# Second-layer node work split into own, neighbour and statistics stages, placed at different points of the edge loop, with matching changes to the group-scheduling helpers

A Trainium2 kernel in raw Bass, reviewed for correctness before it was run.

## The reference

~~~python
import numpy as np
import jax
import jax.numpy as jnp
def _softmax(x, axis=-1):
    return jax.nn.softmax(x, axis=axis)
def _gelu(x):
    return jax.nn.gelu(x, approximate=True)
def _silu(x):
    return jax.nn.silu(x)
def _sigmoid(x):
    return jax.nn.sigmoid(x)
def _layernorm(x, axis=-1, eps=1e-05):
    m = jnp.mean(x, axis=axis, keepdims=True)
    v = jnp.var(x, axis=axis, keepdims=True)
    return (x - m) / jnp.sqrt(v + eps)
def _scatter_add(tgt, idx, src, axis=0):
    return tgt.at[idx].add(src)
def _segment_sum(src, seg, n):
    return jax.ops.segment_sum(src, seg, n)
kernel_name = 'mk_gnn_preln_d2_gnn_r8_723199'
def setup_inputs(seed: int=0):
    np.random.seed(seed)
    _w = jnp.asarray
    def _rec_inputs():
        import jax
        import jax.numpy as jnp
        _gk = jax.random.key(seed)
        x = -0.0001006 + 1 * jax.random.normal(jax.random.fold_in(_gk, 1), (12500, 96), jnp.float32)
        src = jax.random.randint(jax.random.fold_in(_gk, 2), (200000,), 0, 12500, jnp.int32)
        dst = jax.random.randint(jax.random.fold_in(_gk, 3), (200000,), 0, 12500, jnp.int32)
        _o = jnp.argsort(dst, stable=True)
        src = src[_o]
        dst = dst[_o]
        edge_attr_96 = 5.93493e-05 + 1.00006 * jax.random.normal(jax.random.fold_in(_gk, 11), (200000, 96), jnp.float32)
        return (x, src, dst, edge_attr_96)
    x, src, dst, edge_attr_96 = _rec_inputs()
    def _L0_gnn_setup():
        import jax, jax.numpy as jnp
        import numpy as np
        N_NODES = 6250
        N_EDGES = 100000
        IN_DIM = 96
        NUM_HEADS = 8
        HEAD_DIM = IN_DIM // NUM_HEADS
        key = jax.random.key(seed)
        ks = jax.random.split(key, 11)
        s = 1.0 / np.sqrt(IN_DIM)
        return {'x': jax.random.normal(ks[0], (N_NODES, IN_DIM), dtype=jnp.float32), 'edge_index': jax.random.randint(ks[1], (2, N_EDGES), 0, N_NODES, dtype=jnp.int64), 'edge_attr': jax.random.normal(ks[2], (N_EDGES, IN_DIM), dtype=jnp.float32), 'Wq': jax.random.normal(ks[3], (IN_DIM, IN_DIM), dtype=jnp.float32) * s, 'bq': jax.random.normal(ks[4], (IN_DIM,), dtype=jnp.float32) * s, 'Wk': jax.random.normal(ks[5], (IN_DIM, IN_DIM), dtype=jnp.float32) * s, 'bk': jax.random.normal(ks[6], (IN_DIM,), dtype=jnp.float32) * s, 'We': jax.random.normal(ks[7], (IN_DIM, IN_DIM), dtype=jnp.float32) * s, 'be': jax.random.normal(ks[8], (IN_DIM,), dtype=jnp.float32) * s, 'Wv': jax.random.normal(ks[9], (IN_DIM, IN_DIM), dtype=jnp.float32) * s, 'bv': jax.random.normal(ks[10], (IN_DIM,), dtype=jnp.float32) * s}
    _L0_gnn_all = _L0_gnn_setup()
    _L0_gnn_in = {k: v for k, v in _L0_gnn_all.items() if k in ('Wq', 'bq', 'Wk', 'bk', 'We', 'be', 'Wv', 'bv')}
    del _L0_gnn_all
    def _L1_gnn_setup():
        import jax, jax.numpy as jnp
        import numpy as np
        BN_EPS = 1e-05
        key = jax.random.key(seed)
        ks = jax.random.split(key, 5)
        N, E, D = (6250, 100000, 96)
        x = jax.random.normal(ks[0], (N, D), dtype=jnp.float32)
        edge_index = jax.random.randint(ks[1], (2, E), 0, N, dtype=jnp.int64)
        Wl = jax.random.normal(ks[2], (D, D), dtype=jnp.float32) / np.sqrt(D)
        bl = jnp.zeros((D,), dtype=jnp.float32)
        Wr = jax.random.normal(ks[3], (D, D), dtype=jnp.float32) / np.sqrt(D)
        gamma = jnp.ones((D,), dtype=jnp.float32)
        beta = jnp.zeros((D,), dtype=jnp.float32)
        return {'x': x, 'edge_index': edge_index, 'Wl': Wl, 'bl': bl, 'Wr': Wr, 'gamma': gamma, 'beta': beta}
    _L1_gnn_all = _L1_gnn_setup()
    _L1_gnn_in = {k: v for k, v in _L1_gnn_all.items() if k in ('Wl', 'bl', 'Wr', 'gamma', 'beta')}
    del _L1_gnn_all
    return {'x': x, 'src': src, 'dst': dst, 'edge_attr_96': edge_attr_96, 'L0_gnn_Wq': _L0_gnn_in['Wq'], 'L0_gnn_bq': _L0_gnn_in['bq'], 'L0_gnn_Wk': _L0_gnn_in['Wk'], 'L0_gnn_bk': _L0_gnn_in['bk'], 'L0_gnn_We': _L0_gnn_in['We'], 'L0_gnn_be': _L0_gnn_in['be'], 'L0_gnn_Wv': _L0_gnn_in['Wv'], 'L0_gnn_bv': _L0_gnn_in['bv'], 'L1_gnn_Wl': _L1_gnn_in['Wl'], 'L1_gnn_bl': _L1_gnn_in['bl'], 'L1_gnn_Wr': _L1_gnn_in['Wr'], 'L1_gnn_gamma': _L1_gnn_in['gamma'], 'L1_gnn_beta': _L1_gnn_in['beta']}
def reference(x, src, dst, edge_attr_96, L0_gnn_Wq, L0_gnn_bq, L0_gnn_Wk, L0_gnn_bk, L0_gnn_We, L0_gnn_be, L0_gnn_Wv, L0_gnn_bv, L1_gnn_Wl, L1_gnn_bl, L1_gnn_Wr, L1_gnn_gamma, L1_gnn_beta):
    import jax
    import jax.numpy as jnp
    def _L0_gnn_ref(x, edge_index, edge_attr, Wq, bq, Wk, bk, We, be, Wv, bv):
        import jax, jax.numpy as jnp
        import numpy as np
        N_NODES = 6250
        N_EDGES = 100000
        IN_DIM = 96
        NUM_HEADS = 8
        HEAD_DIM = IN_DIM // NUM_HEADS
        N = x.shape[0]
        H, D = (NUM_HEADS, HEAD_DIM)
        Q_h = (x @ Wq + bq).reshape(N, H, D)
        K_h = (x @ Wk + bk).reshape(N, H, D)
        V_h = (x @ Wv + bv).reshape(N, H, D)
        E = (edge_attr @ We + be).reshape(-1, H, D)
        src_idx = edge_index[0]
        dst_idx = edge_index[1]
        src = K_h[src_idx]
        dest = Q_h[dst_idx]
        score = src * dest / jnp.sqrt(jnp.asarray(D, x.dtype))
        score = score * E
        score = jnp.exp(jnp.clip(score.sum(-1, keepdims=True), -5.0, 5.0))
        msg = V_h[src_idx] * score
        wV = jax.ops.segment_sum(msg, dst_idx, num_segments=N)
        Z = jax.ops.segment_sum(score, dst_idx, num_segments=N)
        h_out = wV / (Z + 1e-06)
        return h_out.reshape(N, H * D)
    def _L1_gnn_ref(x, edge_index, Wl, bl, Wr, gamma, beta):
        import jax, jax.numpy as jnp
        import numpy as np
        BN_EPS = 1e-05
        N = x.shape[0]
        src, dst = (edge_index[0], edge_index[1])
        msg_sum = jax.ops.segment_sum(x[src], dst, num_segments=N)
        deg = jax.ops.segment_sum(jnp.ones_like(src, dtype=x.dtype), dst, num_segments=N)
        neigh_mean = msg_sum / jnp.maximum(deg, 1.0)[:, None]
        h = jnp.einsum('nd,od->no', neigh_mean, Wl) + bl + jnp.einsum('nd,od->no', x, Wr)
        mu = h.mean(axis=0)
        var = h.var(axis=0)
        h = (h - mu) * jax.lax.rsqrt(var + BN_EPS) * gamma + beta
        return jax.nn.relu(h)
    edge_index = jnp.stack([src, dst])
    h = jnp.maximum(_layernorm(x, axis=-1), 0.0)
    x = x + _L0_gnn_ref(h, edge_index, edge_attr_96, L0_gnn_Wq, L0_gnn_bq, L0_gnn_Wk, L0_gnn_bk, L0_gnn_We, L0_gnn_be, L0_gnn_Wv, L0_gnn_bv)
    h = jnp.maximum(_layernorm(x, axis=-1), 0.0)
    x = x + _L1_gnn_ref(h, edge_index, L1_gnn_Wl, L1_gnn_bl, L1_gnn_Wr, L1_gnn_gamma, L1_gnn_beta)
    return x
_drawn_inputs = setup_inputs
def setup_inputs(seed=0):
    import zlib
    import numpy as np
    out = dict(_drawn_inputs(seed))
    spreads = {'L1_gnn_bl': (0.0, 0.8), 'L1_gnn_gamma': (1.0, 0.2), 'L1_gnn_beta': (0.0, 0.1)}
    factors = {'L0_gnn_bq': 5.029, 'L0_gnn_bk': 4.815, 'L0_gnn_be': 7.062}
    for name, (base, spread) in spreads.items():
        noise = np.random.default_rng([zlib.crc32(name.encode()), seed]).standard_normal(out[name].shape)
        drawn = base * np.exp(spread * noise) if base else spread * noise
        out[name] = jnp.asarray(drawn.astype(out[name].dtype))
    for name, factor in factors.items():
        out[name] = (out[name] * factor).astype(out[name].dtype)
    return out
~~~

## The kernel before

This version passed the check below.

Parts that the change does not touch are left out, as marked.

~~~python
from contextlib import ExitStack
import concourse.bass as bass
from concourse import mybir
F32 = mybir.dt.float32
BF16 = mybir.dt.bfloat16
I32 = mybir.dt.int32
I16 = mybir.dt.int16
ALU = mybir.AluOpType
ACT = mybir.ActivationFunctionType
AX_X = mybir.AxisListType.X
P = 128
HEADS = 8
PARTS = 3
WIN = P // PARTS
ROWS_W = WIN * PARTS
TILES = 4
ROWS = P * TILES
RING = 4
EPS = 1e-5
Z_EPS = 1e-6
CLIP = 5.0
ROUND = 1.5 * 2.0 ** 23
def graph_attention_then_sage_kernel(nc, x, src, dst, edge_attr_t, Wq, bq, Wk, bk, We, be, Wv, bv,
                                     Wl, bl, Wr, gamma, beta, out):
    N, D = x.shape
    E = src.shape[0]
    DH = D // HEADS
    KV = 2 * D
    KVQ = 3 * D
    MSG = D + HEADS
    NB = -(-(-(-E // ROWS)) // RING) * RING
    RINGS = NB // RING
    G = -(-N // ROWS)
    NT = G * TILES
    NPAD = G * ROWS
    FULL = N // P
    REST = N - FULL * P
    USED = -(-N // P)
    LASTB = NB - RING
    STRIDE = (RINGS - 2) // (G - 1)
    BPG = STRIDE * RING
    LATE = RING - 1
    QCH = NB // 4
    WHOLE = E // ROWS
# ... lines 45 to 54 left out
    kv_tab = nc.dram_tensor("kv_tab", [NPAD, KV], F32, kind="Internal").ap()
    q_tab = nc.dram_tensor("q_tab", [NPAD * PARTS, D], BF16, kind="Internal").ap()
    rel_tab = nc.dram_tensor("rel_tab", [NB, ROWS], I16, kind="Internal").ap()
    h1_tab = nc.dram_tensor("h1_tab", [NPAD, D], F32, kind="Internal").ap()
# ... lines 59 to 62 left out
    with ExitStack() as ctx:
        def sb(name, shape, dt=F32):
            return ctx.enter_context(nc.sbuf_tensor(name, shape, dt))
        def sem(name):
            return ctx.enter_context(nc.semaphore(name))
# ... lines 68 to 136 left out
        psum = ctx.enter_context(nc.psum_tensor("psum", [P, 8, 512], F32))
# ... lines 138 to 203 left out
        s_msq_step = sem("s_msq_step")
        s_mstd = sem("s_mstd")
        s_mrstd = sem("s_mrstd")
        s_h1 = sem("s_h1")
        s_h1st = sem("s_h1st")
        s_acc0 = sem("s_acc0")
        s_sel1 = sem("s_sel1")
        s_agg1 = sem("s_agg1")
        s_acc1 = sem("s_acc1")
        s_pass1 = sem("s_pass1")
        s_zero_ps = sem("s_zero_ps")
        s_own_ld = sem("s_own_ld")
        s_own_ps = sem("s_own_ps")
        s_own_t = sem("s_own_t")
        s_fst = sem("s_fst")
        s_lin = sem("s_lin")
        s_deg_step = sem("s_deg_step")
        s_neigh = sem("s_neigh")
        s_hh = sem("s_hh")
        s_first = sem("s_first")
        s_first_step = sem("s_first_step")
        s_hc = sem("s_hc")
        s_fsq = sem("s_fsq")
        s_stat = sem("s_stat")
        s_bn_step = sem("s_bn_step")
        s_var = sem("s_var")
        s_bstd = sem("s_bstd")
        s_shift = sem("s_shift")
        s_scaled = sem("s_scaled")
        s_shifted = sem("s_shifted")
        s_o = sem("s_o")
        s_out = sem("s_out")
        CONSTS = 13
        PADDED, IOTAS, IDENTITY, ONE, ONE_ROWS, CLEARED = 1, 4, 6, 9, 13, 14
        X_FIRST, X_LOADS = 3, 4
# ... lines 239 to 241 left out
        def base_of(eng, b, w):
            first = eng.value_load(base_i[0:1, bass.ds(b, 1)], min_val=0, max_val=N - 1)
            node = first + w * WIN
            return (node + (node > N) * (N - node)).with_bounds(min_val=0, max_val=N)
        def orderly(eng):
            eng.wait_ge(s_base, 1)
            return eng.value_load(orderly_i[0:1, 0:1], min_val=0, max_val=1)
        def edge_steps(eng, w, step, in_order=None, midway=(), behind=()):
            def one(b, k, j):
                step(b, k, w * NB + b, w * RINGS + j,
                     isinstance(b, int) and b == 0, isinstance(b, int) and b == NB - 1, j)
            def rings(g, i0, i1):
                with eng.Fori(i0, i1) as i:
                    j = i + (g * STRIDE + 1)
                    for k in range(RING):
                        one(j * RING + k, k, j)
            def between(stages, g):
                due = [(late, fn) for late, fn in stages if not (isinstance(g, int) and g < late)]
                if due:
                    with eng.If(in_order == 1):
                        for late, fn in due:
                            fn(g - late)
            def group_rings(g):
                if midway and not (isinstance(g, int) and g == 0):
                    rings(g, 0, STRIDE // 2)
                    between(midway, g)
                    rings(g, STRIDE // 2, STRIDE)
                else:
                    rings(g, 0, STRIDE)
                between(behind, g)
            latest = max([late for late, fn in list(midway) + list(behind)], default=0)
            for k in range(RING):
                one(k, k, 0)
            for g in range(latest):
                group_rings(g)
            with eng.Fori(latest, G - 1) as g:
                group_rings(g)
            between(midway, G - 1)
            for k in range(RING):
                one(LASTB + k, k, RINGS - 1)
        def other_groups(eng, in_order, stages):
            with eng.If(in_order == 0):
                with eng.Fori(0, G - 1) as g:
                    for left, fn in stages:
                        fn(g)
            most = max(left for left, fn in stages)
            first = [fn for left, fn in stages if most and not left]
            for fn in first:
                fn(G - 1)
            if most:
                with eng.If(in_order == 1):
                    for g in range(G - 1 - most, G - 1):
                        for left, fn in stages:
                            if g + left >= G - 1:
                                fn(g)
            for left, fn in stages:
                if fn not in first:
                    fn(G - 1)
        def added(g, turns):
            return turns * NB + 2 if turns is not None else g * BPG + (BPG + LATE + 2)
        def node_stages(eng, *stages):
            depth = max(behind for behind, fn in stages)
            start = max(2, depth + depth % 2)
            rounds = (G - start) // 2
            def apart(s):
                for behind, fn in stages:
                    if 0 <= s - behind < G:
                        fn(s - behind, (s - behind) % 2, (s - behind) // 2)
            for s in range(start):
                apart(s)
            with eng.Fori(0, rounds) as r:
                for s in (start, start + 1):
                    for behind, fn in stages:
                        fn(r * 2 + (s - behind), (s - behind) % 2, r + (s - behind) // 2)
            for s in range(start + 2 * rounds, G + depth):
                apart(s)
        def stores(k):
            return 16 * ((G + 1 - k) // 2 + 1)
        def used_rows(g, t):
            return min(max(N - g * ROWS - t * P, 0), P)
        def is_last(g):
            return isinstance(g, int) and g == G - 1
        def group(g):
            return bass.ds(g * TILES, TILES)
        block = ctx.enter_context(nc.Block())
        @block.sync
        def _(sp):
            for s, count in ((s_e, 2), (s_q, 2), (s_kq, RING), (s_kqe, 2), (s_msg, RING),
                             (s_agg, 2), (s_acc, 2), (s_agg1, RING), (s_acc1, 2), (s_sel1, 2),
                             (s_ht_ps, 2), (s_ht, 2), (s_kvq, 2), (s_kv_out, 2), (s_qrest, 2), (s_qlow, 2),
                             (s_kvst[0], 16), (s_kvst[1], 16), (s_qst[0], 16), (s_qst[1], 16),
                             (s_mt, 1), (s_hout, 1), (s_h1, 1), (s_h1st, 16),
                             (s_own_ps, 1), (s_own_t, 1), (s_lin, 1), (s_hh, 1), (s_stat, 1)):
                sp.sem_inc(s, count)
            sp.dma_start(dst_nat[0:QCH, 0:3, :],
                         dst[0:3 * QCH * ROWS].rearrange("(c q e) -> q c e", c=3, e=ROWS)).then_inc(s_dst_nat, 16)
            sp.dma_start(dst_nat[0:WHOLE - 3 * QCH, 3, :],
                         dst[3 * QCH * ROWS:WHOLE * ROWS].rearrange("(q e) -> q e", e=ROWS)).then_inc(s_dst_nat, 16)
            for b in range(WHOLE, NB):
                sp.dma_start(dst_nat[b - 3 * QCH:b - 3 * QCH + 1, 3, :],
                             edges(dst, b).rearrange("(a e) -> a e", a=1)).then_inc(s_dst_nat, 16)
            tile_rows = lambda t0, t1: x[t0 * P:t1 * P, :].rearrange("(t p) f -> p t f", p=P)
            sp.dma_start(x_sb[:, 0:X_FIRST * TILES, :], tile_rows(0, X_FIRST * TILES)).then_inc(s_x_first, 16)
            row = lambda v: v.rearrange("(a d) -> a d", a=1)
            for to, of in ((wkvq[0:D, KV:KVQ], Wq), (wkvq[D:D + 1, KV:KVQ], row(bq)),
                           (wkvq[0:D, 0:D], Wk), (wkvq[0:D, D:KV], Wv), (wkvq[D:D + 1, 0:D], row(bk)),
                           (wkvq[D:D + 1, D:KV], row(bv)), (wl_in[:, :], Wl), (wr_in[:, :], Wr),
                           (we[0:D, :], We), (we[D:D + 1, :], row(be)),
                           (wr[D:D + 1, :], row(bl)), (gamma_b[:, :], row(gamma).to_broadcast([P, D])),
                           (beta_b[:, :], row(beta).to_broadcast([P, D]))):
                sp.dma_start(to, of).then_inc(s_const, 16)
# ... lines 353 to 368 left out
            with sp.Fori(0, passes(sp)) as w:
                def load(b, k, n, turn, first, last, j):
                    sp.wait_ge(s_kq, n + 1)
                    if not only_repeats(b):
                        sp.dma_start(idx[:, k, :], edges(src, b).rearrange("(p t) -> p t", t=TILES)).then_inc(s_idx[k], 16)
                    sp.wait_ge(s_msg, n + 1)
                    sp.dma_start(ea_t[0:D, k, :], edge_attr_t[:, bass.ds(start_of(b), ROWS)]).then_inc(s_ea[k], 16)
                    if first:
                        sp.wait_ge(s_relst, 16)
                        for i in range(2):
# ... lines 379 to 381 left out
                    sp.dma_start(q_win[:, k, :],
                                 q_tab[bass.ds(base_of(sp, b, w) * PARTS, ROWS_W), :]).then_inc(s_qwin[k], 16)
                edge_steps(sp, w, load)
            turns, in_order = passes(sp), orderly(sp)
            sp.wait_ge(s_msg, turns * NB + RING)
            sp.sem_inc(s_gate, 1)
            with sp.Fori(0, turns) as w:
                def load1(b, k, n, turn, first, last, j):
                    if only_repeats(b):
                        return
                    sp.wait_ge(s_agg1, n + 1)
                    sp.dma_start(idx[:, k, :], edges(src, b).rearrange("(p t) -> p t", t=TILES)).then_inc(s_idx1[k], 16)
                def load_own(g):
                    sp.wait_ge(s_h1st, 16 * (G + 1))
                    sp.wait_ge(s_own_ps, g + 1)
                    sp.sem_inc(s_gate, 1)
                    sp.dma_start(normed[:, 0, :, :], node_rows(h1_tab, g)).then_inc(s_own_ld, 16)
                edge_steps(sp, w, load1, in_order, behind=[(0, load_own)])
            other_groups(sp, in_order, [(0, load_own)])
            def store_out(g, k, j):
                sp.wait_ge(s_o, g + 1)
                if is_last(g):
                    for t in range(TILES):
                        rows = used_rows(g, t)
                        if rows:
                            at = g * ROWS + t * P
                            sp.dma_start(out[at:at + rows, :], h_sb[0:rows, g * TILES + t, :]).then_inc(s_out, 16)
                else:
                    sp.dma_start(node_rows(out, g), h_sb[:, group(g), :]).then_inc(s_out, 16)
            node_stages(sp, (0, store_out))
            sp.wait_ge(s_out, 16 * (G - 1 + USED - (G - 1) * TILES))
        @block.gpsimd
        def _(pool):
            def made(ins, count=[0]):
# ... lines 416 to 427 left out
            made(pool.memset(zero[:, :], 0.0))
            made(pool.memset(wl[:, :], 0.0))
            made(pool.memset(wl[D:D + 1, D:D + 1], 1.0))
            made(pool.memset(h_t[D:D + 1, :, :], 1.0))
            made(pool.memset(ea_t[D:D + 1, :, :], 1.0))
            made(pool.memset(acc[:, :], 0.0))
# ... lines 434 to 441 left out
            with pool.Fori(0, passes(pool)) as w:
                def gather(b, k, n, turn, first, last, j):
                    if only_repeats(b):
                        return
# ... lines 446 to 449 left out
                    for t in range(TILES):
                        pool.indirect_dma_start(
                            out=kv_slot[k][:, t, :], out_offset=None, in_=kv_tab[:, :],
                            in_offset=bass.IndirectOffsetOnAxis(ap=idx[:, k, t:t + 1], axis=0)).then_inc(s_kv[k], 16)
                edge_steps(pool, w, gather)
            pool.wait_ge(s_acc0, 1)
            for k in range(RING):
# ... lines 457 to 459 left out
            with pool.Fori(0, passes(pool)) as w:
                def gather1(b, k, n, turn, first, last, j):
                    if only_repeats(b):
                        return
                    pool.wait_ge(s_idx1[k], gathers(k, w, j) * 16)
                    pool.sem_inc(s_gate, 1)
                    for t in range(TILES):
                        pool.indirect_dma_start(
                            out=h1_slot[k][:, t, 0:D], out_offset=None, in_=h1_tab[:, :],
                            in_offset=bass.IndirectOffsetOnAxis(ap=idx[:, k, t:t + 1], axis=0)).then_inc(s_h1g[k], 16)
                edge_steps(pool, w, gather1)
            pool.wait_ge(s_shift, 1)
            def shift(g, k, j):
# ... lines 473 to 479 left out
        def _(pe):
            pe.wait_ge(s_pool, ONE_ROWS)
            pe.wait_ge(s_diag, 8)
            for c in range(4):
                part = slice(c * QCH, (c + 1) * QCH)
                pe.matmul(bank[2][0:1, part], ones[0:QCH, 0:1], diag_mn[0:QCH, part], start=True, stop=True)
                mm = pe.matmul(bank[3][0:1, part], ones[0:QCH, 0:1], diag_mx[0:QCH, part], start=True, stop=True)
            mm.then_inc(s_bc, 1)
            pe.wait_ge(s_rel_f, 4)
            for c in range(4):
                turned = rel_f[0:QCH, c, :].rearrange("q (p t) -> q t p", t=TILES)
                for t in range(TILES):
                    mm = pe.transpose(bank[4 + c][:, t * QCH:(t + 1) * QCH], turned[:, t, :], ident[0:QCH, 0:QCH])
            mm.then_inc(s_rel_t, 1)
            pe.wait_ge(s_const, 16 * CONSTS)
            pe.transpose(bank[0][0:D, 0:D], wl_in[:, :], ident[0:D, 0:D])
            pe.transpose(bank[0][0:D, P:P + D], wr_in[:, :], ident[0:D, 0:D]).then_inc(s_wt, 1)
            def turn_normed(g, k, j):
# ... lines 498 to 500 left out
                for t in range(TILES):
                    mm = pe.transpose(node_banks[k][0:D, t, KVQ:KVQ + P], normed[:, k, t, :], ident[:, :])
                mm.then_inc(s_ht_ps, 1)
            def project(k, tiles):
                for t in tiles:
                    mm = pe.matmul(node_banks[k][:, t, 0:KVQ], h_t[:, k, t * P:(t + 1) * P], wkvq[:, :],
                                   start=True, stop=True)
                return mm
            def project_most(g, k, j):
                pe.wait_ge(s_ht, g + 3)
# ... lines 511 to 518 left out
            pe.wait_ge(s_qrest, G + 2)
            turns, in_order = passes(pe), orderly(pe)
            def turn_sums(g):
                pe.wait_ge(s_mst, g + 1)
                pe.wait_ge(s_hout, g + 1)
                for t in range(TILES):
                    mm = pe.transpose(b_node[:, t * MSG:(t + 1) * MSG], acc_stage[0:MSG, t * P:(t + 1) * P],
                                      ident[0:MSG, 0:MSG])
                mm.then_inc(s_mt, 1)
            with pe.Fori(0, turns) as w:
                def aggregate(k, n):
                    pe.wait_ge(s_msg, n + 1 + RING)
                    pe.wait_ge(s_acc, n + 1)
                    for t in range(TILES):
                        mm = pe.matmul(b_agg[k % 2][0:MSG, 0:WIN], msg[:, k % 2, t, :], sel[:, k % 2, t, :],
                                       start=(t == 0), stop=(t == TILES - 1))
                    mm.then_inc(s_agg, 1)
                def step(b, k, n, turn, first, last, j):
                    edge = ea_t[:, k, :].rearrange("c (p t) -> c t p", t=TILES)
                    pe.wait_ge(s_ea[k], (turn + 1) * 16)
                    pe.wait_ge(s_kqe, n + 1)
                    for t in range(TILES):
                        mm = pe.matmul(b_e[k % 2][:, t * D:(t + 1) * D], edge[:, t, :], we[:, :],
                                       start=True, stop=True)
                    mm.then_inc(s_e, 1)
                    pe.wait_ge(s_qwin[k], (turn + 1) * 16)
                    pe.wait_ge(s_sel_t, n + 1)
                    pe.wait_ge(s_kq, n + RING - 1)
                    for t in range(TILES):
                        mm = pe.matmul(b_q[k % 2][:, t * D:(t + 1) * D], sel_t[:, k % 2, t, :], q_win[:, k, :],
                                       start=True, stop=True)
                    mm.then_inc(s_q, 1)
                    if not first:
                        aggregate((k - 1) % RING, n - 1)
                    if last:
                        aggregate(k, n)
                edge_steps(pe, w, step, in_order, midway=[(1, turn_sums)])
            other_groups(pe, in_order, [(0, turn_sums)])
            def products(g):
                pe.wait_ge(s_own_ld, g * 16 + 16)
                pe.wait_ge(s_own_t, g + 1)
                for t in range(TILES):
                    mm = pe.transpose(b_own_t[0:D, t * P:(t + 1) * P], normed[:, 0, t, :], ident[:, :])
                mm.then_inc(s_own_ps, 1)
                pe.wait_ge(s_fst, g + 1)
                pe.wait_ge(s_hh, g + 1)
                for t in range(TILES):
                    pe.matmul(b_neigh[:, t * (D + 1):(t + 1) * (D + 1)], acc_stage[0:D + 1, t * P:(t + 1) * P], wl[:, :],
                              start=True, stop=True)
                pe.wait_ge(s_own_t, g + 2)
                for t in range(TILES):
                    mm = pe.matmul(b_own[:, t * D:(t + 1) * D], h_t[:, 0, t * P:(t + 1) * P], wr[:, :],
                                   start=True, stop=True)
                mm.then_inc(s_lin, 1)
                if not is_last(g):
                    with pe.If(g == 0):
                        pe.wait_ge(s_hh, 2)
                        pe.matmul(b_first[:, 0:TILES * D], ones[:, :], h_sb[:, group(0), :], start=True,
                                  stop=True).then_inc(s_first, 1)
                pe.wait_ge(s_hc, g + 1)
                pe.wait_ge(s_fsq, g + 1)
                if is_last(g):
                    for t in range(TILES):
                        rows = used_rows(g, t)
                        if rows:
                            at = slice(t * D, (t + 1) * D)
                            pe.matmul(b_sum[:, at], ones[0:rows, :], h_sb[0:rows, g * TILES + t, :],
                                      start=False, stop=True, skip_group_check=True)
                            mm = pe.matmul(b_sum_sq[:, at], ones[0:rows, :], node_squares[0:rows, t, :],
                                           start=False, stop=True, skip_group_check=True)
                else:
                    pe.matmul(b_sum[:, 0:TILES * D], ones[:, :], h_sb[:, group(g), :],
                              start=False, stop=False, skip_group_check=True)
                    mm = pe.matmul(b_sum_sq[:, 0:TILES * D], ones[:, :], node_squares, start=False, stop=False,
                                   skip_group_check=True)
                mm.then_inc(s_stat, 1)
            pe.wait_ge(s_ones_col, RING)
            pe.wait_ge(s_zero_ps, 1)
            with pe.Fori(0, turns) as w:
                def step1(b, k, n, turn, first, last, j):
                    if not only_repeats(b):
                        pe.wait_ge(s_h1g[k], gathers(k, w, j) * (16 * TILES))
                    pe.wait_ge(s_sel1, n + 3)
                    pe.wait_ge(s_acc1, n + 1)
                    for t in range(TILES):
                        mm = pe.matmul(b_agg[k % 2][0:D + 1, 0:WIN], h1_slot[k][:, t, :], sel[:, k % 2, t, :],
                                       start=(t == 0), stop=(t == TILES - 1))
                    mm.then_inc(s_agg1, 1)
                edge_steps(pe, w, step1, in_order, behind=[(0, products)])
            other_groups(pe, in_order, [(0, products)])
        @block.scalar
        def _(act):
            def deviation(k):
                return nc.scalar.activation(node_sq[:, k, :], node_sq[:, k, :], ACT.Sqrt, bias=eps[:, 0:1], scale=1.0 / D)
            act.wait_ge(s_const, 16 * CONSTS)
            nc.scalar.mul(wkvq[:, KV:KVQ], wkvq[:, KV:KVQ], float(DH) ** -0.5).then_inc(s_wq, 1)
            act.wait_ge(s_pool, ONE)
            def root(g, k, j):
                act.wait_ge(s_sqsum, g + 1)
                deviation(k).then_inc(s_std, 1)
            def parts_out(g, k, j):
                act.wait_ge(s_kvq, g + 3)
                act.wait_ge(s_qst[k], (j + 1) * 16)
                act.wait_ge(s_kvst[k], (j + 1) * 16)
                nc.scalar.copy(q_out[:, k, :, 0, :], node_banks[k][:, :, KV:KVQ])
                nc.scalar.copy(kv_out[:, k, :, :], node_banks[k][:, :, 0:KV]).then_inc(s_kv_out, 1)
            def square(g, k, j):
                act.wait_ge(s_cent, g + 1)
                nc.scalar.activation(squares[:, k, :, :], centred[:, k, :, :], ACT.Square).then_inc(s_sq, 1)
            def cut_off(g, k, j):
                act.wait_ge(s_ht_ps, g + 3)
                act.wait_ge(s_kvq, g + 1)
                nc.scalar.activation(h_t[0:D, k, :].rearrange("f (t p) -> f t p", p=P),
                                     node_banks[k][0:D, :, KVQ:KVQ + P], ACT.Relu).then_inc(s_ht, 1)
            def second_part(g, k, j):
                act.wait_ge(s_qrest, g + 3)
                nc.scalar.copy(q_out[:, k, :, 1, :], q_rest[:, k, :, :]).then_inc(s_qmid, 1)
            node_stages(act, (1, root), (3, parts_out), (0, square), (3, second_part), (1, cut_off))
            turns, in_order = passes(act), orderly(act)
            def stage_sums(g, turns=None):
                columns = acc[:, bass.ds(g * ROWS, ROWS)]
                act.wait_ge(s_acc, added(g, turns))
                act.wait_ge(s_mt, g + 1)
                act.sem_inc(s_gate, 1)
                nc.scalar.copy(acc_stage[0:MSG, :], columns).then_inc(s_mst, 1)
                act.wait_ge(s_mst, g + 1)
                act.sem_inc(s_gate, 1)
                nc.scalar.copy(columns, zero[0:MSG, :].to_broadcast([MSG, ROWS])).then_inc(s_clear, 1)
            def normalise(g):
                act.wait_ge(s_msq_step, g * 2 + 2)
                deviation(0).then_inc(s_mstd, 1)
                act.wait_ge(s_mrstd, g + 1)
                act.wait_ge(s_h1st, g * 16 + 16)
                for t in range(TILES):
                    made = nc.scalar.activation(normed[:, 0, t, :], centred[:, 0, t, :], ACT.Relu, scale=node_r[:, 0, t:t + 1])
                made.then_inc(s_h1, 1)
                act.wait_ge(s_h1, g + 2)
                nc.scalar.dma_start(node_rows(h1_tab, g), normed[:, 0, :, :]).then_inc(s_h1st, 16)
            with act.Fori(0, turns) as w:
                def step(b, k, n, turn, first, last, j):
                    act.wait_ge(s_clip, n + 1)
                    act.wait_ge(s_agg, n + 1)
                    nc.scalar.activation(msg[:, k % 2, :, D:MSG], score[:, :].rearrange("p (t h) -> p t h", h=HEADS),
                                         ACT.Exp).then_inc(s_exp, 1)
                edge_steps(act, w, step, in_order, midway=[(2, normalise)], behind=[(0, stage_sums)])
            other_groups(act, in_order, [(0, lambda g: stage_sums(g, turns)), (1, normalise)])
            def second_layer(g, turns=None):
                act.wait_ge(s_acc1, added(g, turns))
                act.wait_ge(s_lin, g + 1)
                act.sem_inc(s_gate, 1)
                nc.scalar.copy(acc_stage[0:D + 1, :], acc[0:D + 1, bass.ds(g * ROWS, ROWS)]).then_inc(s_fst, 1)
                act.wait_ge(s_own_ps, g + 2)
                nc.scalar.copy(h_t[0:D, 0, :], b_own_t[0:D, :]).then_inc(s_own_t, 1)
                act.wait_ge(s_hc, g + 1)
                act.wait_ge(s_stat, g + 1)
                act.sem_inc(s_gate, 1)
                nc.scalar.activation(node_squares, h_sb[:, group(g), :], ACT.Square).then_inc(s_fsq, 1)
            with act.Fori(0, turns) as w:
                edge_steps(act, w, lambda b, k, n, turn, first, last, j: None, in_order, behind=[(0, second_layer)])
            other_groups(act, in_order, [(0, lambda g: second_layer(g, turns))])
            act.wait_ge(s_var, 1)
            nc.scalar.activation(scale_b[:, :], scale_b[:, :], ACT.Sqrt, bias=eps[:, 0:1]).then_inc(s_bstd, 1)
        @block.vector
        def _(dve):
            def per_node(v):
                return v.unsqueeze(2).to_broadcast([P, TILES, D])
            def per_feature(v):
                return v.unsqueeze(1).to_broadcast([P, TILES, D])
            def counted(s_step, before):
                count = [0]
                def step(ins):
                    count[0] += 1
                    ins.then_inc(s_step, 1)
                    dve.wait_ge(s_step, before + count[0])
                return step
# ... lines 694 to 703 left out
            for c in range(4):
                for diag, col in ((diag_mn, col_mn), (diag_mx, col_mx)):
                    nc.vector.tensor_scalar(diag[0:QCH, c * QCH:(c + 1) * QCH], ident[0:QCH, 0:QCH], col[0:QCH, c:c + 1],
                                            None, ALU.mult).then_inc(s_diag, 1)
            for c in range(4):
                nc.vector.tensor_scalar(rel_f[0:QCH, c, :], dst_nat[0:QCH, c, :], col_mn[0:QCH, c:c + 1],
                                        None, ALU.subtract).then_inc(s_rel_f, 1)
            dve.wait_ge(s_rel_f, 4)
            nc.vector.tensor_copy(rel_nat[0:QCH, :, :], rel_f[0:QCH, :, :]).then_inc(s_rel, 1)
            step(nc.vector.tensor_copy(iota_p, iota_pi))
            step(nc.vector.tensor_scalar(third, iota_p, (PARTS - 1) / 2.0, 1.0 / PARTS, ALU.subtract, ALU.mult))
            step(nc.vector.tensor_scalar(third, third, ROUND, None, ALU.add))
            step(nc.vector.tensor_scalar(row_node[:, :], third, ROUND, -float(WIN), ALU.subtract, ALU.add))
            nc.vector.tensor_copy(iota_w[:, :], iota_i[:, :])
# ... lines 718 to 721 left out
            step(nc.vector.tensor_scalar(span_m, span_m, (WIN - 1) / 2.0, 1.0 / WIN, ALU.subtract, ALU.mult))
            step(nc.vector.tensor_scalar(span_m, span_m, ROUND, None, ALU.add))
            step(nc.vector.tensor_scalar(span_m, span_m, ROUND, 1.0, ALU.subtract, ALU.add))
            step(nc.vector.tensor_copy(passes_i[0:1, :], span_m))
            step(nc.vector.tensor_tensor(early[:, LATE:NB], due_i[:, 0:NB - LATE], base_r[:, LATE:NB], ALU.is_gt))
            step(nc.vector.tensor_reduce(early_m, early[:, LATE:NB], AX_X, ALU.max))
            step(nc.vector.tensor_tensor(early_m, early_m, span_m, ALU.add))
            nc.vector.tensor_scalar(orderly_i[0:1, :], early_m, 1.0, None, ALU.is_equal)
            dve.wait_ge(s_rel_t, 1)
            for c in range(4):
                step(nc.vector.tensor_scalar(dst_rel0[:, c * QCH:(c + 1) * QCH, :].rearrange("p q t -> p t q"),
                                             bank[4 + c][:, 0:TILES * QCH].rearrange("p (t q) -> p t q", t=TILES),
                                             float(WIN), None, ALU.add))
            for b in range(WHOLE, NB):
                rep = repeated_partitions(b)
# ... lines 737 to 741 left out
            dve.wait_ge(s_pool, ONE_ROWS)
            nc.vector.tensor_copy(wl[0:D, 0:D], bank[0][0:D, 0:D])
            nc.vector.tensor_copy(wr[0:D, :], bank[0][0:D, P:P + D]).then_inc(s_wt_sb, 1)
            def sum_squares(g, k, j):
                dve.wait_ge(s_sq, g + 1)
                nc.vector.reduce_sum(node_sq[:, k, :], squares[:, k, :, :], AX_X).then_inc(s_sqsum, 1)
            def centre(g, k, j):
                if isinstance(g, int) and g == 0:
                    dve.wait_ge(s_x_first, 16)
                if isinstance(g, int) and g == X_FIRST:
                    dve.wait_ge(s_x, 16 * (X_LOADS + 1))
                spread(x_sb[:, group(g), :], k, counted(s_sum_step, g), s_cent)
# ... lines 754 to 765 left out
            def move_windows(done, w, turned):
                nc.vector.tensor_scalar(dst_rel[:, :, :], dst_rel[:, :, :], float(WIN), None,
                                        ALU.subtract).then_inc(done, 1)
                if turned:
                    nc.vector.tensor_scalar(row_node[:, :], row_node[:, :], float(WIN), None, ALU.add).then_inc(done, 1)
                dve.wait_ge(done, (w + 1) * (2 if turned else 1))
            def select(b, k):
# ... lines 773 to 811 left out
            with dve.Fori(0, turns) as w:
                move_windows(s_pass, w, True)
                def select_t(b, k, n, turn):
                    dve.wait_ge(s_dstrow[k], (turn + 1) * 16)
                    dve.wait_ge(s_q, n + 1)
                    nc.vector.tensor_scalar(sel_t[:, k % 2, :, :], dst_row[:, k, :].rearrange("w (p t) -> w t p", t=TILES),
                                            row_node[0:ROWS_W, 0:1], None, ALU.is_equal).then_inc(s_sel_t, 1)
                def step(b, k, n, turn, first, last, j):
                    if first:
                        select_t(b, k, n, turn)
# ... lines 822 to 848 left out
                edge_steps(dve, w, step, in_order, midway=[(1, add_means), (2, factors)], behind=[(1, centre1)])
            dve.wait_ge(s_acc, turns * NB + 2)
            nc.vector.tensor_copy(dst_rel[:, :, :], dst_rel0[:, :, :]).then_inc(s_acc0, 1)
            other_groups(dve, in_order, [(0, add_means), (1, centre1), (1, factors)])
            def second_layer(g):
                rows = h_sb[:, group(g), :]
                products = b_neigh[:, 0:TILES * (D + 1)].rearrange("p (t f) -> p t f", f=D + 1)
                own_step = counted(s_deg_step, g * 2)
                dve.wait_ge(s_lin, g + 2)
                own_step(nc.vector.tensor_scalar(node_sum[:, 0, :].unsqueeze(2), products[:, :, D:D + 1], 1.0, None, ALU.max))
                own_step(nc.vector.reciprocal(node_r[:, 0, :], node_sum[:, 0, :]))
# ... lines 860 to 863 left out
                nc.vector.tensor_tensor(rows, b_own[:, 0:TILES * D].rearrange("p (t f) -> p t f", f=D), centred[:, 0, :, :],
                                        ALU.add).then_inc(s_hh, 1)
                if not is_last(g):
                    with dve.If(g == 0):
# ... lines 868 to 870 left out
                        first_step(nc.vector.tensor_scalar(first_mean[:, :], first_mean[:, :], 1.0 / ROWS, None, ALU.mult))
                dve.wait_ge(s_hh, g + 2)
                dve.sem_inc(s_gate, 1)
                nc.vector.tensor_tensor(rows, rows, per_feature(first_mean[:, :]), ALU.subtract).then_inc(s_hc, 1)
# ... lines 875 to 879 left out
            with dve.Fori(0, turns) as w:
                move_windows(s_pass1, w, False)
                def step1(b, k, n, turn, first, last, j):
                    dve.wait_ge(s_agg1, n + 3)
                    dve.sem_inc(s_gate, 1)
# ... lines 885 to 891 left out
            step = counted(s_bn_step, 0)
            dve.wait_ge(s_stat, G + 1)
            nc.vector.reduce_sum(mean_b[:, :], over_tiles(b_sum), AX_X)
            step(nc.vector.reduce_sum(scale_b[:, :], over_tiles(b_sum_sq), AX_X))
# ... lines 896 to 915 left out
_INS = ['x', 'src', 'dst', 'edge_attr_96', 'L0_gnn_Wq', 'L0_gnn_bq', 'L0_gnn_Wk', 'L0_gnn_bk', 'L0_gnn_We', 'L0_gnn_be',
        'L0_gnn_Wv', 'L0_gnn_bv', 'L1_gnn_Wl', 'L1_gnn_bl', 'L1_gnn_Wr', 'L1_gnn_gamma', 'L1_gnn_beta']
def kernel(**inputs):
# ... lines 919 to 924 left out
    for name in _INS:
# ... lines 926 to 928 left out
        args.append(nc.dram_tensor(f"in_{name}_dram", a.shape, _mybir.dt.from_np(a.dtype), kind="ExternalInput").ap())
    out = nc.dram_tensor("out_0_dram", arrays["in_x_dram"].shape, _mybir.dt.float32, kind="ExternalOutput").ap()
# ... lines 931 to 934 left out
~~~

## The change

The second layer's per-group work on the tensor engine is divided so that the node's own product runs half-way through a group's edge rings, the neighbour product at its end, and the statistics sums one group later. The tensor engine should then wait less on the scalar and vector engines. A new semaphore, `s_own_lin`, protects `h_t` between the own matmul and the next copy into it. `edge_steps` and `other_groups` are generalised to stages with lateness 0 midway and to "-1" stages, whose last group already runs inside the edge loop when the groups are in order.

~~~diff
--- before.py
+++ after.py
@@ -215,8 +215,9 @@
         s_own_ld = sem("s_own_ld")
         s_own_ps = sem("s_own_ps")
         s_own_t = sem("s_own_t")
         s_fst = sem("s_fst")
+        s_own_lin = sem("s_own_lin")
         s_lin = sem("s_lin")
         s_deg_step = sem("s_deg_step")
         s_neigh = sem("s_neigh")
         s_hh = sem("s_hh")
@@ -261,9 +262,9 @@
                     with eng.If(in_order == 1):
                         for late, fn in due:
                             fn(g - late)
             def group_rings(g):
-                if midway and not (isinstance(g, int) and g == 0):
+                if any(not (isinstance(g, int) and g < late) for late, fn in midway):
                     rings(g, 0, STRIDE // 2)
                     between(midway, g)
                     rings(g, STRIDE // 2, STRIDE)
                 else:
@@ -283,20 +284,23 @@
             with eng.If(in_order == 0):
                 with eng.Fori(0, G - 1) as g:
                     for left, fn in stages:
                         fn(g)
+                for left, fn in stages:
+                    if left < 0:
+                        fn(G - 1)
             most = max(left for left, fn in stages)
-            first = [fn for left, fn in stages if most and not left]
-            for fn in first:
-                fn(G - 1)
-            if most:
+            if most > 0:
+                for left, fn in stages:
+                    if left == 0:
+                        fn(G - 1)
                 with eng.If(in_order == 1):
                     for g in range(G - 1 - most, G - 1):
                         for left, fn in stages:
                             if g + left >= G - 1:
                                 fn(g)
             for left, fn in stages:
-                if fn not in first:
+                if left > 0 or left == most:
                     fn(G - 1)
         def added(g, turns):
             return turns * NB + 2 if turns is not None else g * BPG + (BPG + LATE + 2)
         def node_stages(eng, *stages):
@@ -330,9 +334,9 @@
                              (s_agg, 2), (s_acc, 2), (s_agg1, RING), (s_acc1, 2), (s_sel1, 2),
                              (s_ht_ps, 2), (s_ht, 2), (s_kvq, 2), (s_kv_out, 2), (s_qrest, 2), (s_qlow, 2),
                              (s_kvst[0], 16), (s_kvst[1], 16), (s_qst[0], 16), (s_qst[1], 16),
                              (s_mt, 1), (s_hout, 1), (s_h1, 1), (s_h1st, 16),
-                             (s_own_ps, 1), (s_own_t, 1), (s_lin, 1), (s_hh, 1), (s_stat, 1)):
+                             (s_own_ps, 1), (s_own_t, 1), (s_own_lin, 1), (s_lin, 1), (s_hh, 1), (s_stat, 1)):
                 sp.sem_inc(s, count)
             sp.dma_start(dst_nat[0:QCH, 0:3, :],
                          dst[0:3 * QCH * ROWS].rearrange("(c q e) -> q c e", c=3, e=ROWS)).then_inc(s_dst_nat, 16)
             sp.dma_start(dst_nat[0:WHOLE - 3 * QCH, 3, :],
@@ -395,10 +399,10 @@
                     sp.wait_ge(s_h1st, 16 * (G + 1))
                     sp.wait_ge(s_own_ps, g + 1)
                     sp.sem_inc(s_gate, 1)
                     sp.dma_start(normed[:, 0, :, :], node_rows(h1_tab, g)).then_inc(s_own_ld, 16)
-                edge_steps(sp, w, load1, in_order, behind=[(0, load_own)])
-            other_groups(sp, in_order, [(0, load_own)])
+                edge_steps(sp, w, load1, in_order, midway=[(0, load_own)])
+            other_groups(sp, in_order, [(-1, load_own)])
             def store_out(g, k, j):
                 sp.wait_ge(s_o, g + 1)
                 if is_last(g):
                     for t in range(TILES):
@@ -553,29 +557,33 @@
                     if last:
                         aggregate(k, n)
                 edge_steps(pe, w, step, in_order, midway=[(1, turn_sums)])
             other_groups(pe, in_order, [(0, turn_sums)])
-            def products(g):
+            def own_product(g):
                 pe.wait_ge(s_own_ld, g * 16 + 16)
                 pe.wait_ge(s_own_t, g + 1)
                 for t in range(TILES):
                     mm = pe.transpose(b_own_t[0:D, t * P:(t + 1) * P], normed[:, 0, t, :], ident[:, :])
                 mm.then_inc(s_own_ps, 1)
+                pe.wait_ge(s_own_t, g + 2)
+                pe.wait_ge(s_hh, g + 1)
+                for t in range(TILES):
+                    mm = pe.matmul(b_own[:, t * D:(t + 1) * D], h_t[:, 0, t * P:(t + 1) * P], wr[:, :],
+                                   start=True, stop=True)
+                mm.then_inc(s_own_lin, 1)
+            def neighbour_product(g):
                 pe.wait_ge(s_fst, g + 1)
                 pe.wait_ge(s_hh, g + 1)
                 for t in range(TILES):
-                    pe.matmul(b_neigh[:, t * (D + 1):(t + 1) * (D + 1)], acc_stage[0:D + 1, t * P:(t + 1) * P], wl[:, :],
-                              start=True, stop=True)
-                pe.wait_ge(s_own_t, g + 2)
-                for t in range(TILES):
-                    mm = pe.matmul(b_own[:, t * D:(t + 1) * D], h_t[:, 0, t * P:(t + 1) * P], wr[:, :],
+                    mm = pe.matmul(b_neigh[:, t * (D + 1):(t + 1) * (D + 1)], acc_stage[0:D + 1, t * P:(t + 1) * P], wl[:, :],
                                    start=True, stop=True)
                 mm.then_inc(s_lin, 1)
                 if not is_last(g):
                     with pe.If(g == 0):
                         pe.wait_ge(s_hh, 2)
                         pe.matmul(b_first[:, 0:TILES * D], ones[:, :], h_sb[:, group(0), :], start=True,
                                   stop=True).then_inc(s_first, 1)
+            def sum_group(g):
                 pe.wait_ge(s_hc, g + 1)
                 pe.wait_ge(s_fsq, g + 1)
                 if is_last(g):
                     for t in range(TILES):
@@ -603,10 +611,10 @@
                     for t in range(TILES):
                         mm = pe.matmul(b_agg[k % 2][0:D + 1, 0:WIN], h1_slot[k][:, t, :], sel[:, k % 2, t, :],
                                        start=(t == 0), stop=(t == TILES - 1))
                     mm.then_inc(s_agg1, 1)
-                edge_steps(pe, w, step1, in_order, behind=[(0, products)])
-            other_groups(pe, in_order, [(0, products)])
+                edge_steps(pe, w, step1, in_order, midway=[(0, own_product)], behind=[(0, neighbour_product), (1, sum_group)])
+            other_groups(pe, in_order, [(-1, own_product), (0, neighbour_product), (1, sum_group)])
         @block.scalar
         def _(act):
             def deviation(k):
                 return nc.scalar.activation(node_sq[:, k, :], node_sq[:, k, :], ACT.Sqrt, bias=eps[:, 0:1], scale=1.0 / D)
@@ -661,22 +669,25 @@
                     nc.scalar.activation(msg[:, k % 2, :, D:MSG], score[:, :].rearrange("p (t h) -> p t h", h=HEADS),
                                          ACT.Exp).then_inc(s_exp, 1)
                 edge_steps(act, w, step, in_order, midway=[(2, normalise)], behind=[(0, stage_sums)])
             other_groups(act, in_order, [(0, lambda g: stage_sums(g, turns)), (1, normalise)])
-            def second_layer(g, turns=None):
+            def own_transposed(g):
+                act.wait_ge(s_own_ps, g + 2)
+                act.wait_ge(s_own_lin, g + 1)
+                nc.scalar.copy(h_t[0:D, 0, :], b_own_t[0:D, :]).then_inc(s_own_t, 1)
+            def stage_and_square(g, turns=None):
                 act.wait_ge(s_acc1, added(g, turns))
                 act.wait_ge(s_lin, g + 1)
                 act.sem_inc(s_gate, 1)
                 nc.scalar.copy(acc_stage[0:D + 1, :], acc[0:D + 1, bass.ds(g * ROWS, ROWS)]).then_inc(s_fst, 1)
-                act.wait_ge(s_own_ps, g + 2)
-                nc.scalar.copy(h_t[0:D, 0, :], b_own_t[0:D, :]).then_inc(s_own_t, 1)
                 act.wait_ge(s_hc, g + 1)
                 act.wait_ge(s_stat, g + 1)
                 act.sem_inc(s_gate, 1)
                 nc.scalar.activation(node_squares, h_sb[:, group(g), :], ACT.Square).then_inc(s_fsq, 1)
             with act.Fori(0, turns) as w:
-                edge_steps(act, w, lambda b, k, n, turn, first, last, j: None, in_order, behind=[(0, second_layer)])
-            other_groups(act, in_order, [(0, lambda g: second_layer(g, turns))])
+                edge_steps(act, w, lambda b, k, n, turn, first, last, j: None, in_order,
+                           midway=[(0, own_transposed)], behind=[(0, stage_and_square)])
+            other_groups(act, in_order, [(-1, own_transposed), (0, lambda g: stage_and_square(g, turns))])
             act.wait_ge(s_var, 1)
             nc.scalar.activation(scale_b[:, :], scale_b[:, :], ACT.Sqrt, bias=eps[:, 0:1]).then_inc(s_bstd, 1)
         @block.vector
         def _(dve):
~~~

## The check

The check is the build for the chip, then a run in the instruction-level simulator with its race detector on. The run must end, and the outputs must be finite and agree with the reference within bounds. The ways it can end:

A. it passes
B. a data race: two accesses to the same memory (SBUF, PSUM or DRAM) that nothing orders, a PSUM bank conflict among them
C. a semaphore race: a wait that different increments can meet, or an increment or clear that is not ordered with a wait and can change what the wait sees
D. deadlock or hang: instructions wait on each other for ever, whether the build finds the cycle, the simulator stops, or the run times out
E. NaN or inf turns up in an output or on the way
F. wrong values: finite, but they differ from the reference by more than the check allows
G. a read of memory that was never written or still holds another tile's data, or an access out of bounds
H. the build refuses the kernel: no space, an operand or instruction that the hardware rules do not allow, or a check of the builder such as low-precision accumulation
I. the chip stops the program with an error

## The review, before the run

Sizes: N=12500, E=200000, NB=392, RINGS=98, G=25, STRIDE=4, BPG=16. The sorted random destinations should give one pass and `in_order == 1`.

**Steady state, in order**
- `b_own_t`: the transpose for g waits `s_own_t >= g+1`, so copy g-1 is done. The ACT copy waits `s_own_ps >= g+2`. Safe.
- `h_t[:,0]`: the ACT copy waits `s_own_lin >= g+1` (initial 1 plus g own products). The PE matmul waits `s_own_t >= g+2`. Safe.
- `b_own`, `b_neigh`: both rewrites wait `s_hh >= g+1`. DVE reads after `s_lin >= g+2`, which PE program order places after the own matmuls. Safe.
- `acc_stage`: ACT waits `s_lin >= g+1`; PE waits `s_fst >= g+1`. Safe.
- `node_squares`: ACT waits `s_stat >= g+1`; PE waits `s_fsq`. Safe unless it aliases a DVE scratch buffer. Its allocation is not shown.
- `b_first`: DVE may still read it while `own_product(1)` runs, so it needs its own bank. Two `b_agg`, two sums, `b_neigh`, `b_own`, `b_own_t` and `b_first` make exactly eight.

**Deadlock**
At the end of group g, PE runs `neighbour_product(g)` and then `sum_group(g-1)`. ACT's square for g-1 needs `s_stat >= g`, which comes from `sum_group(g-2)` one group earlier. `added(g)` = 16g+21 is reached by DVE at block 16g+19. SP reaches its midway point needing only PE steps four blocks back. No cycle was found.

**Tail in `other_groups`**
- PE, `[(-1, own), (0, neighbour), (1, sum)]`: most=1. It runs neighbour(24), sum(23), sum(24); own(24) already ran in `between(midway, G - 1)`. `s_stat` ends at 26. Correct.
- ACT, `[(-1, own_transposed), (0, ...)]`: most=0, so only the 0 stage matches the last loop. Correct.
- SP, `[(-1, load_own)]`: `most` is -1. The last loop tests `if left > 0 or left == most`, and -1 == -1, so `load_own(24)` runs **again**. It already ran in `edge_steps`, or under `If(in_order == 0)`.

**The second load**
`load_own(24)` waits `s_own_ps >= 25`, which holds once own(23) has transposed. That satisfies both copies.

Between the two, SP waits only for `s_agg1` in the last ring. Block 390 needs 391, meaning PE step 386, and block 391 only repeats and is skipped. PE runs step 386 before own(24). SP never waits on `s_own_ld`.

The second DMA therefore writes `normed[:, 0, :, :]` with no order against the first DMA's write. It also has no order against the PE transposes of own(24), which read that buffer. The Trainium skill's DMA page says DMAs on one queue are not ordered in their writes and only the completion semaphore orders them.

The bytes are identical, so values would survive, but the race detector is on. `s_own_ld` also goes to 416 while PE waits for 400, so that wait can be met by a mix of both DMAs' increments. The overlapping write precedes the second DMA's increments, so a data race should show first; a semaphore race is the close alternative.

**Another doubt**
PE's `latest` is now 1, so `neighbour_product(0)` is built with a Python integer. `with pe.If(g == 0)` then receives a plain `True`. If the builder wants an expression, the build refuses it.

**Other checks**
Operand shapes are unchanged. Layer-one readers of the reused PSUM banks finish before `s_h1st` reaches 16·26, which gates own(0). Numerics are the same sums in the same group order.

Least trusted place: the final loop of `other_groups` for a list whose only stage is -1.

A 8%, B 46%, C 22%, D 4%, E 1%, F 2%, G 1%, H 15%, I 1%

Forecast: B.

## The result

The version failed with a data race.

~~~text
RaceCondition: Single-core race (core 0)
WRITE(normed) without proper synchronization with prior op WRITE(normed) that updates s_own_ld to 400, but this WRITE only waited on s_own_ld >= 384. Both are SDMA packets (numbered per (queue, engine) ring, over the whole run, in the order their producers registered them): prior is packets on HWDGE queue of SP (qSPDynamicHW) engines 0,1,2,3,4,5,6,7,8,9,10,11,12,13,14,15 (#2050 on engine 0); current is packets on HWDGE queue of SP (qSPDynamicHW) engines 0,1,2,3,4,5,6,7,8,9,10,11,12,13,14,15 (#2054 on engine 0): same ring (engine 0), but no packet from #2050 up to (not including) #2054 carries  [cut]
Prior Instruction I-887 :  SP DMACopy out=[dt.float32@normed_set:[[768, 128], [96, 4], [1, 96]]] in=[dt.float32@h1_tab_set+1179648:[[96, 128], [12288, 4], [1, 96]]] queue=qSPDynamicHW mode=Copy oob_is_err=True cce_op=AluOpType.bypass single_packet=False ant_dge_precooked=True  update:S[s_own_ld]+=16
Current Instruction I-934 :  SP DMACopy out=[dt.float32@normed_set:[[768, 128], [96, 4], [1, 96]]] in=[dt.float32@h1_tab_set+1179648:[[96, 128], [12288, 4], [1, 96]]] queue=qSPDynamicHW mode=Copy oob_is_err=True cce_op=AluOpType.bypass single_packet=False ant_dge_precooked=True  update:S[s_own_ld]+=16
~~~

## The repair

A later version passed the same check. Against the failing version:

~~~diff
--- before.py
+++ after.py
@@ -293,19 +293,19 @@
                 for left, fn in stages:
                     if left == 0:
                         fn(G - 1)
                 with eng.If(in_order == 1):
                     for g in range(G - 1 - most, G - 1):
                         for left, fn in stages:
                             if g + left >= G - 1:
                                 fn(g)
             for left, fn in stages:
-                if left > 0 or left == most:
+                if left > 0 or left == most == 0:
                     fn(G - 1)
         def added(g, turns):
             return turns * NB + 2 if turns is not None else g * BPG + (BPG + LATE + 2)
         def node_stages(eng, *stages):
             depth = max(behind for behind, fn in stages)
             start = max(2, depth + depth % 2)
             rounds = (G - start) // 2
             def apart(s):
                 for behind, fn in stages:
~~~

## Why

**The fault.** SP issues the load of the last group, `load_own(24)`, twice, and nothing orders the second DMA behind the first.

With N = 12500 and `ROWS` = 512, `G` is 25. SP's new call is `other_groups(sp, in_order, [(-1, load_own)])`. A stage marked -1 has already done its last group by the final loop of `other_groups`:

- If the groups are in order, `between(midway, G - 1)` in `edge_steps` ran it.
- If not, the new `if left < 0:` loop under `eng.If(in_order == 0)` ran it.

The final loop tests `if left > 0 or left == most:`. SP's list holds only the -1 stage, so `most` is -1, the test is true, and `fn(G - 1)` runs again.

The other lists escape. ACT has -1 and 0, so `most` is 0 and -1 does not match. PE has -1, 0 and 1, so `most` is 1.

**How the message comes about.** Both instructions read `h1_tab_set+1179648`. Dividing by 96 gives row 12288, which is 24 · 512, so both load group 24 into `normed`. The first is the 25th load and brings `s_own_ld` to 25 · 16 = 400.

The second load waits `s_own_ps >= g + 1`, that is 25. The semaphore starts at 1, so 24 own products satisfy it, the last being `own_product(23)`. That product waited `s_own_ld >= 23 * 16 + 16`, which is 384. This is the value in the message: through PE, SP knows of 384 and not of 400.

On the in-order path with one pass, SP's later waits do not help. The last one on `s_agg1` is `s_agg1 >= 391` for block 390, which PE step 386 satisfies, counting the initial 4. PE reaches `own_product(24)`, which waits for 400, only after step 387. Sharing the SP queue does not order the writes either. The Trainium skill's DMA page says descriptors in one queue of one engine start in order, but an earlier write may still be unfinished when a later one completes.

**The repair.** One line changes: `if left > 0 or left == most == 0:`. For SP, `most` is -1, so the final loop calls nothing and `load_own(24)` runs once on either value of `in_order`. ACT's 0 stage still matches, as do the first-layer lists whose `most` is 0. PE's `sum_group` still enters through `left > 0`, and its 0 stage was called earlier. This removes the superfluous DMA, so it is a cure and does not merely silence the check. The later version passed.

The new `s_own_lin`, the split of `products`, the `any(...)` test in `group_rings` and the placement of the stages are not themselves at fault. All are unchanged in the passing version.

**Not settled.** The second load has too little ordering whether the first load came from `edge_steps` or from the `in_order == 0` branch. The second DMA is also unordered with PE's transposes of `normed` in `own_product(24)`, and it disturbs the 400 wait. The run stopped before it could report either.

## On a chip

Harm is possible; how likely it is was not measured. Both DMAs write the same bytes, so the overlapping writes alone would not change a value. However, PE's wait for 400 could be met by a mix of increments from the two DMAs, letting the transposes read rows of group 23 on partitions where the first load had not landed. The skill's DMA page describes this for two DMAs sharing one semaphore. By the code, on the in-order path the first load would have to be still unfinished after SP has issued three index loads and seen PE step 386 complete; none of this was run on a chip.

## The review in hindsight

The forecast and the cause were right. The deciding step was evaluating `most` for each engine's list separately: "`most` is -1. The last loop tests `if left > 0 or left == most`, and -1 == -1". The review then checked what the second load waits for, `s_own_ps >= 25`, and found it already satisfied by `own_product(23)`. That is exactly the chain behind the 384 in the message.

One sentence is too mild: "The bytes are identical, so values would survive". The review's next sentence says that the wait for 400 can be met by mixed increments. Such a wait could let PE read stale rows of group 23, so identical bytes do not by themselves protect the result.

The doubt about `with pe.If(g == 0)` receiving a plain `True` did not hold. The failing version was built and simulated as far as group 24, and the passing version keeps the same lines.

## What to carry to other kernels

When a scheduling helper gains a new kind of stage, evaluate its conditions for every caller's list, including a list that holds only the new kind. A test against a maximum, such as `left == most`, changes meaning when all entries are negative. Count how often each stage runs its last group on each branch. For a repeated DMA into one buffer, look for a wait on the first one's full completion count; sharing a queue does not order the writes.
